# Cross-attention with RoPE, layer norms and a 4-bit dense layer

A Trainium2 kernel in raw Bass, and a series of changes to it. Each change is traced through the code, then its result is given.

Each engine runs its own instruction stream with a loop over two halves of the batch, and each half holds 1024 tokens as eight tiles of 128. SP loads inputs and weights and stores results; PE transposes tiles through the `BK_T` banks and multiplies. For every operand of `products` ACT writes a rounded float32r high part and DVE or Pool the remainder, and `products` adds three of the four cross products. Attention runs as 16 pairs of four units per half, followed by a layer norm and a dense layer whose 4-bit weights DVE unpacks inside `scores`. Counting semaphores order the accesses, with thresholds that grow by a fixed amount per half `hf`.

## The inputs

The reference program's inputs, by name, type and shape:

~~~text
x: float32 [8, 256, 1024]
ctx_4096: float32 [8, 256, 1024]
pos_BxS2: int32 [8, 256]
mask_BxSxS2_ik0: int32 [8, 256, 256]
L0_xattn_Wq: float32 [1024, 4096]
L0_xattn_Wk: float32 [1024, 1024]
L0_xattn_Wv: float32 [1024, 1024]
L0_xattn_Wo: float32 [4096, 1024]
L0_ffn_qweight: int32 [128, 1024]
L0_ffn_qzeros: int32 [8, 128]
L0_ffn_scales: float32 [8, 1024]
L0_ffn_bias: float32 [1024]
~~~

## The kernel

This version passes the check below. Parts that the changes do not touch are left out, as marked.

~~~python
from contextlib import ExitStack
import numpy as np
import concourse.bass as bass
from concourse import mybir
ALU = mybir.AluOpType
ACT = mybir.ActivationFunctionType
F32 = mybir.dt.float32
F32R = mybir.dt.float32r
I32 = mybir.dt.int32
U8 = mybir.dt.uint8
AX = mybir.AxisListType
P = 128
E = 1024
KT = E // P
B, S = 8, 256
H, KVH, D = 32, 8, 128
HD2 = D // 2
HALVES = 2
HB = B // HALVES
T = HB * S
TT = T // P
CH = 2
CB = HB // CH
CT = T // CH
NW = 512
NH = E // NW
PAIRS = H // 2
PU = 4
UNITS = PAIRS * PU
MAX_POS, THETA = 1024, 10000.0
SCALE = float(np.float32(1.0) / np.sqrt(np.float32(D)))
MASKED = float(np.float32(-1e9) * np.sqrt(np.float32(D)))
EPS = 1e-5
BITS = 4
NIB = 32 // BITS
GS = 128
RAW_V = 4
RAW_A = 2 * RAW_V + KVH
RAW_B0 = RAW_A + 2
RAW_C0 = RAW_A + PAIRS * PU
RAWS = RAW_C0 + 2
KVU = 2 * TT + 2 * KVH
K0 = TT
V1 = TT + 2 * KVH
TR_CS, TR_X = 2 * TT, 2 * TT + TT // 2
TR_X2 = TR_X + 2 * TT
TRS = TR_X2 + 2 * TT
WOS = TT * NH
BK_S, BK_Q, BK_T, BK_O, BK_W = 0, 2, 3, 5, 6
def rope_table():
    steps = np.arange(0, D, 2, dtype=np.float32) / np.float32(D)
    inv_freq = np.float32(1) / np.power(THETA, steps.astype(np.float64)).astype(np.float32)
    freqs = np.arange(MAX_POS, dtype=np.float32)[:, None] * inv_freq[None]
    cos = np.cos(freqs.astype(np.float64)).astype(np.float32)
    sin = np.sin(freqs.astype(np.float64)).astype(np.float32)
    return np.concatenate([cos, cos, sin, -sin], axis=1)
def build(nc, x, ctx4, pos, mask, wq, wk, wv, wo, qweight, qzeros, scales, bias, table, ident, out):
# ... lines 58 to 66 left out
    with ExitStack() as stack:
        def sb(name, shape, dt):
            return stack.enter_context(nc.sbuf_tensor(name, shape, dt))
        def sem(name):
            return stack.enter_context(nc.semaphore(name))
        def fori(eng, *span):
            return eng.Fori(*span)
        act_t = sb("act_t", [P, 2 * KT * T], F32R)
# ... lines 75 to 97 left out
        ps = stack.enter_context(nc.psum_tensor("ps", [P, 8, NW], F32))
        k_dram = nc.dram_tensor("k_scratch", [KVH, P, 2, T], F32, kind="Internal").ap()
        v_dram = nc.dram_tensor("v_scratch", [KVH, P, TT, 2, D], F32, kind="Internal").ap()
# ... lines 101 to 114 left out
        gathered = scores[:, :].rearrange("p (t c) -> p t c", t=TT)
        probs_v = probs[:, :].rearrange("p (b q k) -> p b q k", b=CB, q=2)
        normed = [probs[:, :], rope_tmp[:, :, :].rearrange("p a n -> p (a n)")]
        zeros_i = scores[:, 0:E].bitcast(I32)
        w_int = scores[:, E:E + NW].bitcast(I32)
        w_f32 = scores[:, E + NW:E + 2 * NW]
        bias_rows = rope_cos[:, 0:E]
        raw_i = [r[:, :].bitcast(I32) for r in raw]
        ident_in, zero_words_in = sem("ident_in"), sem("zero_words_in")
        pos_in, mask_in, bias_in = sem("pos_in"), sem("mask_in"), sem("bias_in")
        ctx_in = [sem(f"ctx_in{t}") for t in range(TT)]
        x_in = [sem(f"x_in{t}") for t in range(TT)]
        raw_in = [sem(f"raw_in{i}") for i in range(2)]
        table_in = sem("table_in")
        kv_stored = [sem(f"kv_stored{s}") for s in range(4)]
        k_in = [sem(f"k_in{c}") for c in range(CH)]
        v_in = [sem(f"v_in{c}") for c in range(CH)]
        out_stored = [sem(f"out_stored{t}") for t in range(TT)]
        raw_hi, raw_split = sem("raw_hi"), sem("raw_split")
        tr_done, tr_first, tr_second = sem("tr_done"), sem("tr_first"), sem("tr_second")
        idx_ready, idx_step = sem("idx_ready"), sem("idx_step")
# ... lines 136 to 140 left out
        s_done, s_masked, max_done, max_ready = sem("s_done"), sem("s_masked"), sem("max_done"), sem("max_ready")
        exp_done, inv_ready, p_ready = sem("exp_done"), sem("inv_ready"), sem("p_ready")
        pt_done, pt_hi, pt_lo = sem("pt_done"), sem("pt_hi"), sem("pt_lo")
        ot_done, ot_hi, ot_lo = sem("ot_done"), sem("ot_hi"), sem("ot_lo")
        wo_done, wo_added = sem("wo_done"), sem("wo_added")
        z_step, biased = sem("z_step"), sem("biased")
        w_step, w_full, w_hi, w_lo = sem("w_step"), sem("w_full"), sem("w_hi"), sem("w_lo")
        ffn_done, ffn_added = sem("ffn_done"), sem("ffn_added")
        block = stack.enter_context(nc.Block())
        def constant_wait(eng):
            eng.wait_ge(ident_in, 16)
        def products(eng, dst, left, right, n):
            for k in range(n):
                lh, ll = left(k)
                rh, rl = right(k)
                eng.matmul(dst, lh, rh, start=(k == 0), stop=False)
                eng.matmul(dst, lh, rl, start=False, stop=False)
                last = eng.matmul(dst, ll, rh, start=False, stop=(k == n - 1))
            return last
        @block.sync
        def _(sp):
            sp.dma_start(identity[:, :], ident).then_inc(ident_in, 16)
            sp.dma_start(zero_words[:, :],
                         qzeros.rearrange("g (a w) -> g a w", a=1).broadcast_to([KT, P // KT, E // NIB])
                         ).then_inc(zero_words_in, 16)
            with fori(sp, 0, HALVES) as hf:
                def load_raw(i, src):
                    sp.wait_ge(raw_split, hf * RAWS + max(i - 1, 0))
                    dst = raw_i[i % 2] if src.dtype == I32 else raw[i % 2][:, :]
                    if len(src.shape) == 3:
                        dst = dst.rearrange("p (a c) -> p a c", a=src.shape[1])
                    sp.dma_start(dst, src).then_inc(raw_in[i % 2], 16)
                def load_ctx(t):
                    sp.dma_start(rows[:, t, :], c_rows[hf, t]).then_inc(ctx_in[t], 16)
                def store_kv(k):
                    sp.wait_ge(kv_lo, hf * KVU + (k + 1))
                    s = k % 4
                    for part in range(2):
                        src = kv_out[s][:, part, :].bitcast(F32)
                        n, t = (0, k) if k < K0 else (1, k - V1)
                        sp.dma_start(
                            v_dram[4 * n:4 * n + 4, :, t, part, :].rearrange("g p d -> p g d"),
                            src.rearrange("p (g d) -> p g d", d=D)).then_inc(kv_stored[s], 16)
                sp.dma_start(idx[:, :], pos_cols[hf], allow_slow_non_contiguous=True).then_inc(pos_in, 16)
                for t in range(TT):
                    sp.wait_ge(out_stored[t], hf * 16)
                    load_ctx(t)
                    if t < 2:
# ... lines 189 to 195 left out
                def load_x(t):
                    sp.wait_ge(tr_done, hf * TRS + 2 * t + 2)
                    sp.dma_start(rows[:, t, :], x_rows[hf, t]).then_inc(x_in[t], 16)
                load_x(0)
                load_x(1)
                for k in range(K0):
                    store_kv(k)
                    if k + 2 < TT:
                        load_x(k + 2)
                sp.wait_ge(tr_second, hf * TRS + TR_X)
                sp.dma_start(score_i, mask_rows[hf]).then_inc(mask_in, 16)
                load_raw(8, wv_blocks[1, 2])
                load_raw(9, wv_blocks[1, 3])
                load_raw(10, wk_heads[2])
                load_raw(11, wk_heads[3])
                for h in range(KVH):
                    for c in range(CH):
                        k = K0 + 2 * h + c
                        sp.wait_ge(kv_lo, hf * KVU + (k + 1))
                        for part in range(2):
                            sp.dma_start(k_dram[h, :, part, c * CT:(c + 1) * CT],
# ... lines 217 to 221 left out
                def load_kv(c, head, units):
                    if units is not None:
                        sp.wait_ge(ot_done, units)
                    sp.dma_start(k_parts[c].bitcast(F32),
                                 k_dram[head, :, :, c * CT:(c + 1) * CT]).then_inc(k_in[c], 16)
                    sp.dma_start(v_parts[c].bitcast(F32),
                                 v_dram[head, :, c * TT // 2:(c + 1) * TT // 2]).then_inc(v_in[c], 16)
                for s in range(4):
                    sp.wait_ge(kv_stored[s], (hf + 1) * (KVU // 4 * 32))
                load_kv(0, 0, None)
                load_kv(1, 0, None)
                def pair(p, last=False):
                    for u in range(PU):
# ... lines 235 to 240 left out
                        slot = i % 2
                        sp.wait_ge(raw_split, hf * RAWS + p * PU + (i - 1))
                        dst = raw[slot][:, :].rearrange("p (a c) -> p a c", a=src.shape[1])
                        sp.dma_start(dst, src).then_inc(raw_in[slot], 16)
                        if not last and u == 3:
                            load_kv(0, (p + 1) // 2, hf * UNITS + p * PU + 2)
# ... lines 247 to 251 left out
                load_raw(RAW_C0 + 1, scales.rearrange("g (a n) -> g a n", a=1).broadcast_to([KT, P // KT, E]))
                sp.wait_ge(q_rot, (hf + 1) * UNITS)
                sp.dma_start(bias_rows, bias.rearrange("(a n) -> a n", a=1).broadcast_to([P, E])).then_inc(bias_in, 16)
                for t in range(TT):
                    sp.wait_ge(ffn_added, hf * TT * NH + TT + t + 1)
                    sp.dma_start(o_rows[hf, t], rows[:, t, :]).then_inc(out_stored[t], 16)
            for t in range(TT):
                sp.wait_ge(out_stored[t], HALVES * 16)
        @block.tensor
        def _(pe):
            pe.wait_ge(ident_in, 16)
            with fori(pe, 0, HALVES) as hf:
                def transposes(r, tiles):
                    pe.wait_ge(tr_second, hf * TRS + max(r - 1, 0))
                    for i, tile in enumerate(tiles):
                        last = pe.transpose(ps[:, BK_T + r % 2, i * P:(i + 1) * P], tile, identity[:, :])
                    last.then_inc(tr_done, 1)
                def ctx_tile(t):
                    pe.wait_ge(ctx_in[t], hf * 16 + 16)
                    for g in range(2):
                        transposes(2 * t + g, [rows[:, t, (4 * g + i) * P:(4 * g + i + 1) * P] for i in range(4)])
                def norm_tile(r0, t, count):
                    pe.wait_ge(ln_rows, hf * 2 * TT + count)
                    for g in range(2):
                        transposes(r0 + 2 * t + g, [normed[t % 2][:, (4 * g + i) * P:(4 * g + i + 1) * P]
                                                    for i in range(4)])
                def kv_bank(k):
                    pe.wait_ge(kv_lo, hf * KVU + max(k - 1, 0))
                    return ps[:, BK_W + k % 2, :]
                def value_unit(k, t):
                    products(pe, kv_bank(k),
                             lambda i: [act_v[:, part, i, t * P:(t + 1) * P] for part in range(2)],
                             lambda i: [wv_parts[:, i, part, :] for part in range(2)], KT).then_inc(kv_done, 1)
                pe.wait_ge(ffn_added, hf * (TT * NH))
                ctx_tile(0)
                ctx_tile(1)
                pe.wait_ge(raw_split, hf * RAWS + RAW_V)
                for t in range(TT):
                    pe.wait_ge(tr_second, hf * TRS + 2 * t + 2)
# ... lines 291 to 296 left out
                with fori(pe, 0, KVH // 2) as hh:
                    for j in range(2):
                        for c in range(CH):
                            k = K0 + 2 * j + c
                            if c == 0:
                                pe.wait_ge(raw_split, hf * RAWS + hh * 2 + (RAW_B0 - RAW_A) + 7 + j)
                            pe.wait_ge(kv_lo, hf * KVU + hh * 4 + (k - 1))
                            products(pe, ps[:, BK_W + k % 2, :],
                                     lambda i: [wq_parts[:, j, i, part, :] for part in range(2)],
                                     lambda i: [act_v[:, part, i, c * CT:(c + 1) * CT] for part in range(2)],
                                     KT).then_inc(kv_done, 1)
                for t in range(TT):
                    value_unit(V1 + t, t)
                    if t >= 1:
                        norm_tile(TR_X, t - 1, t)
                norm_tile(TR_X, TT - 1, TT)
                def query_unit(v_unit, j, c, weights):
                    pe.wait_ge(raw_split, weights)
                    pe.wait_ge(q_rot, v_unit)
                    products(pe, ps[:, BK_Q, :],
                             lambda i: [wq_parts[:, j, i, part, :] for part in range(2)],
                             lambda i: [act_v[:, part, i, c * CT:(c + 1) * CT] for part in range(2)],
                             KT).then_inc(q_done, 1)
                def output_part(part, first_tile, n, weights, fresh=False):
                    c = first_tile // (TT // CH)
                    pe.wait_ge(raw_split, weights)
                    for i in range(TT // CH):
                        if fresh and i < 2:
                            pe.wait_ge(kv_lo, (hf + 1) * KVU)
                        else:
                            pe.wait_ge(wo_added, part + (i - 1))
                        products(pe, ps[:, BK_W + i % 2, :],
                                 lambda j: [o_parts[:, c, j, l, i * P:(i + 1) * P] for l in range(2)],
                                 lambda j: [wo_parts[:, n, j, l, :] for l in range(2)], 2).then_inc(wo_done, 1)
                def unit(p, u, first=False, last=False):
                    j, c = u % 2, u // 2
                    at = hf * UNITS + p * PU + u
                    pe.wait_ge(q_lo, at + 1)
                    if j == 0:
                        pe.wait_ge(k_in[c], hf * (16 * PAIRS) + p * 16 + 16)
                    for b in range(CB):
                        pe.wait_ge(s_masked, at * 2 if first and u == 0 else at * 2 - 1 + b)
                        for qt in range(2):
                            q0 = b * S + qt * P
# ... lines 341 to 354 left out
                    for b in range(CB):
                        pe.wait_ge(p_ready, at * 2 + b + 1)
                        pe.wait_ge(pt_lo, at * 2 if first and u == 0 else at * 2 + b - 1)
                        for kt in range(2):
                            for qt in range(2):
# ... lines 360 to 372 left out
                    if j == 0:
                        pe.wait_ge(v_in[c], hf * (16 * PAIRS) + p * 16 + 16)
                    pe.wait_ge(ot_lo, at)
                    for b in range(CB):
                        pe.wait_ge(pt_lo, at * 2 + b + 1)
                        last_mm = products(pe, ps[:, BK_O, b * S:(b + 1) * S],
                                           lambda kt: [v_parts[c][:, 2 * b + kt, l, :] for l in range(2)],
                                           lambda kt: [probs_t[:, b, kt, l, :] for l in range(2)], 2)
                    last_mm.then_inc(ot_done, 1)
                pe.wait_ge(tr_second, hf * TRS + TR_X2)
                query_unit(hf * UNITS, 0, 0, hf * RAWS + RAW_A + 1)
                for u in range(PU):
                    unit(0, u, first=True)
                with fori(pe, 1, PAIRS - 1) as p:
                    for u in range(PU):
                        unit(p, u)
                for u in range(PU):
                    unit(PAIRS - 1, u, last=True)
                pe.wait_ge(ot_lo, (hf + 1) * UNITS)
                for n in range(NH):
                    output_part(hf * (PAIRS * WOS) + (PAIRS - 1) * WOS + 8 + 4 * n, TT // 2, n,
                                hf * RAWS + RAW_C0)
                def dense_unit(k, n, t):
                    if t == 0:
                        pe.wait_ge(w_lo, hf * (NH * KT) + (n + 1) * KT)
                    pe.wait_ge(ffn_added, hf * (TT * NH) + max(k - 1, 0))
                    products(pe, ps[:, BK_W + k % 2, :],
                             lambda i: [act_v[:, part, i, t * P:(t + 1) * P] for part in range(2)],
                             lambda i: [w_parts[n][:, i, part, :] for part in range(2)], KT).then_inc(ffn_done, 1)
                pe.wait_ge(pt_lo, (hf + 1) * (UNITS * CB))
                norm_tile(TR_X2, 0, TT + 1)
                norm_tile(TR_X2, 1, TT + 2)
                pe.wait_ge(wo_added, (hf + 1) * (PAIRS * WOS))
                for t in range(TT):
                    pe.wait_ge(tr_second, hf * TRS + TR_X2 + 2 * t + 2)
                    dense_unit(t, 0, t)
                    if t + 2 < TT:
                        norm_tile(TR_X2, t + 2, TT + t + 3)
                for t in range(TT):
                    dense_unit(TT + t, 1, t)
        @block.scalar
        def _(act):
            with fori(act, 0, HALVES) as hf:
                def evacuate(r, cols, first=True):
                    act.wait_ge(tr_done, hf * TRS + r + 1)
                    act.activation(cols, ps[:, BK_T + r % 2, :].rearrange("p (k t) -> p k t", t=P),
                                   ACT.Copy).then_inc(tr_first, 1)
                def tile_hi(r0, t):
                    for g in range(2):
                        evacuate(r0 + 2 * t + g, act_v[:, 0, 4 * g:4 * g + 4, t * P:(t + 1) * P])
                def split_hi(i, dst, before=None, more=0, src_shape=None):
                    if before is not None:
                        act.wait_ge(*before)
                    half_slot = hf * (RAWS // 2 * 16)
                    act.wait_ge(raw_in[i % 2], half_slot + more + (i // 2 + 1) * 16)
                    a = dst.shape[1]
                    act.activation(dst, raw[i % 2][:, :].rearrange("p (a c) -> p a c", a=a),
                                   ACT.Copy).then_inc(raw_hi, 1)
                def split_value(i, n, a, before=None):
                    split_hi(i, wv_parts[:, 2 * a:2 * a + 2, 0, :], before)
                def kv_unit_hi(k, more=0, rotated=False):
                    if k >= 4 or rotated:
                        act.wait_ge(kv_stored[k % 4], hf * (KVU // 4 * 32) + more * 32 + (k // 4) * 32)
                    if rotated:
                        act.wait_ge(k_sum, hf * (2 * KVH) + more * 4 + (k - K0 + 1))
                        act.activation(kv_out[k % 4][:, 0, :], rope_tmp[:, 0, :], ACT.Copy).then_inc(kv_hi, 1)
                    else:
                        act.wait_ge(kv_done, hf * KVU + (k + 1))
                        act.activation(kv_out[k % 4][:, 0, :], ps[:, BK_W + k % 2, :], ACT.Copy).then_inc(kv_hi, 1)
                act.wait_ge(ffn_done, hf * (TT * NH))
                for a in range(RAW_V):
                    split_value(a, 0, a)
                    if a % 2:
                        tile_hi(0, a // 2)
                for i in range(2):
                    split_hi(4 + i, wq_parts[:, i, :, 0, :])
                for t in range(TT):
                    kv_unit_hi(t)
                    if t + 2 < TT:
                        tile_hi(0, t + 2)
                act.wait_ge(biased, hf * TT)
                for g in range(TT // 2):
                    r = TR_CS + g
                    act.wait_ge(tr_done, hf * TRS + r + 1)
                    act.activation(
                        rope_cos[:, 2 * g * P:(2 * g + 2) * P].rearrange("p (t q) -> p t q", t=2),
                        ps[:, BK_T + r % 2, :].rearrange("p (t w q) -> p t w q", t=2, w=2)[:, :, 0, :],
                        ACT.Copy).then_inc(tr_first, 1)
                for a in range(RAW_V):
                    split_value(6 + a, 1, a, (kv_done, hf * KVU + K0))
# ... lines 463 to 475 left out
                def query_hi(count):
                    act.wait_ge(q_sum, count)
                    act.activation(q_parts[:, 0, :], rope_tmp[:, 0, :], ACT.Copy).then_inc(q_hi, 1)
# ... lines 479 to 498 left out
                    def split(v, dst, before):
                        i = RAW_B0 + v
                        split_hi(i, dst, before, more=p * 32)
# ... lines 502 to 525 left out
                for u in range(PU):
                    unit(PAIRS - 1, u, last=True)
                act.wait_ge(ln_var, hf * 2 + 2)
                act.activation(ln_tmp[:, 1, :], ln_tmp[:, 0, :], ACT.Sqrt).then_inc(ln_root, 1)
                def weight_hi(n, i):
                    act.wait_ge(w_full, hf * (NH * KT) + n * KT + i + 1)
                    act.activation(w_parts[n][:, i, 0, :], w_f32, ACT.Copy).then_inc(w_hi, 1)
                for i in range(KT):
                    weight_hi(0, i)
                tile_hi(TR_X2, 0)
                tile_hi(TR_X2, 1)
                act.wait_ge(wo_done, (hf + 1) * (PAIRS * WOS))
                for t in range(TT):
                    if t + 2 < TT:
                        tile_hi(TR_X2, t + 2)
                    weight_hi(1, t)
        @block.vector
        def _(dve):
            with fori(dve, 0, HALVES) as hf:
                def lo(dst, src, hi, sem_, value, done):
                    dve.wait_ge(sem_, value)
                    dve.tensor_tensor(dst, src, hi.bitcast(F32), ALU.subtract).then_inc(done, 1)
                def tile_lo(r0, t):
                    for g in range(2):
                        r = r0 + 2 * t + g
                        lo(act_v[:, 1, 4 * g:4 * g + 4, t * P:(t + 1) * P],
                           ps[:, BK_T + r % 2, :].rearrange("p (k t) -> p k t", t=P),
                           act_v[:, 0, 4 * g:4 * g + 4, t * P:(t + 1) * P],
                           tr_first, hf * TRS + r + 1, tr_second)
                def rotate(bank, t0, done):
                    dve.tensor_tensor(rope_tmp[:, 0, :], ps[:, bank, :], rope_cos[:, t0:t0 + CT], ALU.mult)
                    dve.tensor_tensor(rope_tmp[0:HD2, 1, :], ps[HD2:D, bank, :], rope_sin[HD2:D, t0:t0 + CT],
                                      ALU.mult)
                    dve.tensor_tensor(rope_tmp[HD2:D, 1, :], ps[0:HD2, bank, :], rope_sin[0:HD2, t0:t0 + CT],
                                      ALU.mult).then_inc(done, 1)
                def value_lo(k):
                    lo(kv_out[k % 4][:, 1, :], ps[:, BK_W + k % 2, :], kv_out[k % 4][:, 0, :],
                       kv_hi, hf * KVU + k + 1, kv_lo)
                def tile_stats(t):
                    for n in range(NH):
                        dve.bn_stats(stats[:, t, n, :], rows[:, t, n * NW:(n + 1) * NW]).then_inc(ln_chain, 1)
                def inverse_std(which):
                    before = hf * LN_LINKS + which * (LN_LINKS // 2)
                    constant_wait(dve)
                    dve.wait_ge(ln_chain, before + 2 * TT)
                    for t in range(TT):
                        dve.bn_aggr(mean_var[:, t, :], stats[:, t, :, :]).then_inc(ln_chain, 1)
                    dve.wait_ge(ln_chain, before + 3 * TT)
                    dve.tensor_scalar(ln_tmp[:, 0, :], mean_var[:, :, 1], EPS, None, ALU.add).then_inc(ln_var, 1)
                    dve.wait_ge(ln_root, hf * 2 + which + 1)
                    y, w, v = ln_tmp[:, 2, :], ln_tmp[:, 3, :], ln_tmp[:, 0, :]
                    steps = [
                        lambda: dve.reciprocal(y, ln_tmp[:, 1, :]),
                        lambda: dve.tensor_tensor(w, y, y, ALU.mult),
                        lambda: dve.tensor_tensor(w, w, v, ALU.mult),
                        lambda: dve.tensor_scalar(w, w, -0.5, 1.5, ALU.mult, ALU.add),
                        lambda: dve.tensor_tensor(inv_std[:, :], y, w, ALU.mult),
                    ]
                    for i, step in enumerate(steps):
                        step().then_inc(ln_chain, 1)
                        if i == len(steps) - 1:
                            constant_wait(dve)
                        dve.wait_ge(ln_chain, before + 3 * TT + i + 1)
                def normalize(t, which):
                    if t >= 2:
                        dve.wait_ge(tr_done, hf * TRS + (TR_X, TR_X2)[which] + 2 * (t - 1))
                    dst = normed[t % 2]
                    src = rows[:, t, :]
                    if which:
                        dst = dst.rearrange("p (j r) -> p j r", j=NIB)
                        src = src.rearrange("p (r j) -> p j r", j=NIB)
                    dve.tensor_scalar(dst, src, mean_var[:, t, 0:1], inv_std[:, t:t + 1],
                                      ALU.subtract, ALU.mult).then_inc(ln_rows, 1)
                dve.wait_ge(pos_in, hf * 16 + 16)
                dve.tensor_scalar(idx_neg[:, :], idx[:, :], 0, MAX_POS, ALU.is_lt, ALU.mult).then_inc(idx_step, 1)
                constant_wait(dve)
                dve.wait_ge(idx_step, hf * 2 + 1)
                dve.tensor_tensor(idx[:, :], idx[:, :], idx_neg[:, :], ALU.add).then_inc(idx_step, 1)
                dve.wait_ge(idx_step, hf * 2 + 2)
                dve.tensor_scalar(idx[:, :], idx[:, :], 0, MAX_POS - 1, ALU.max, ALU.min).then_inc(idx_ready, 1)
                for t in range(2):
                    tile_lo(0, t)
                for t in range(TT):
                    value_lo(t)
                    if t + 2 < TT:
                        tile_lo(0, t + 2)
                for g in range(TT // 2):
# ... lines 613 to 633 left out
                dve.wait_ge(mask_in, hf * 16 + 16)
                dve.tensor_scalar(mask_v, score_i, 0, None, ALU.not_equal).then_inc(mask_ready, 1)
                dve.wait_ge(mask_ready, hf + 1)
                dve.memset(scores[:, :], MASKED).then_inc(fill_done, 1)
# ... lines 638 to 648 left out
                def query_products(count, c, first=False):
                    dve.wait_ge(q_done, count)
                    if not first:
                        dve.wait_ge(q_lo, count - 1)
                    rotate(BK_Q, c * CT, q_rot)
                def query_lo(count):
                    lo(q_parts[:, 1, :], rope_tmp[:, 0, :], q_parts[:, 0, :], q_hi, count, q_lo)
                def add_output(k, t, n):
                    dve.wait_ge(wo_done, k + 1)
                    dst = rows[:, t, n * NW:(n + 1) * NW]
                    dve.tensor_tensor(dst, ps[:, BK_W + t % 2, :], dst, ALU.add).then_inc(wo_added, 1)
                def unit(p, u, first=False, last=False):
                    j, c = u % 2, u // 2
                    at = hf * UNITS + p * PU + u
                    for b in range(CB):
                        constant_wait(dve)
                        dve.wait_ge(s_done, at * 2 + b + 1)
                        if not (first and u == 0):
                            dve.wait_ge(exp_done, at * 2 + b - 1)
                        dve.copy_predicated(score_v[:, 2 * c + b, :, :], mask_v[:, 2 * c + b, :, :],
                                            ps[:, BK_S + b, :].rearrange("p (q k) -> p q k", q=2)
                                            ).then_inc(s_masked, 1)
                    for b in range(CB):
                        dve.wait_ge(s_masked, at * 2 + b + 1)
                        dve.tensor_reduce(row_max[:, 2 * b:2 * b + 2], score_v[:, 2 * c + b, :, :], AX.X,
                                          ALU.max).then_inc(max_done, 1)
                    for b in range(CB):
                        dve.wait_ge(max_done, at * 2 + b + 1)
                        dve.tensor_scalar(neg_max[:, 2 * b:2 * b + 2], row_max[:, 2 * b:2 * b + 2], -SCALE, None,
# ... lines 678 to 695 left out
                    lo(o_parts[:, c, j, 1, :], ps[:, BK_O, :], o_parts[:, c, j, 0, :], ot_hi, at + 1, ot_lo)
                dve.wait_ge(tr_second, hf * TRS + TR_X2)
                query_products(hf * UNITS + 1, 0, first=True)
                query_lo(hf * UNITS + 1)
# ... lines 700 to 706 left out
                for n in range(NH):
                    for i in range(4):
                        add_output(hf * (PAIRS * WOS) + (PAIRS - 1) * WOS + 8 + 4 * n + i, TT // 2 + i, n)
                dve.wait_ge(wo_added, (hf + 1) * (PAIRS * WOS))
                for t in range(TT):
                    tile_stats(t)
                inverse_std(1)
                dve.wait_ge(exp_done, (hf + 1) * (UNITS * CB))
                dve.wait_ge(p_ready, (hf + 1) * (UNITS * CB))
                dve.wait_ge(pt_done, (hf + 1) * (UNITS * CB))
                dve.wait_ge(q_lo, (hf + 1) * UNITS)
                for t in range(2):
                    normalize(t, 1)
# ... lines 720 to 727 left out
                dve.wait_ge(raw_in[1], raw_c)
                def weights(n, i):
                    cols = slice(n * NW, (n + 1) * NW)
                    k = hf * (NH * KT) + n * KT + i
                    if n or i:
                        dve.wait_ge(w_lo, k)
                    dve.tensor_scalar(w_int, raw_i[0][:, cols], BITS * i, 2 ** BITS - 1,
                                      ALU.logical_shift_right, ALU.bitwise_and).then_inc(w_step, 1)
                    dve.wait_ge(w_step, k * 2 + 1)
                    dve.tensor_tensor(w_f32, w_int, zeros_i[:, cols], ALU.subtract).then_inc(w_step, 1)
                    dve.wait_ge(w_step, k * 2 + 2)
                    dve.tensor_tensor(w_f32, w_f32, raw[1][:, cols], ALU.mult).then_inc(w_full, 1)
                    lo(w_parts[n][:, i, 1, :], w_f32, w_parts[n][:, i, 0, :], w_hi, k + 1, w_lo)
                for i in range(KT):
                    weights(0, i)
                def add_dense(k, t, n):
                    dve.wait_ge(ffn_done, hf * (TT * NH) + k + 1)
                    if n == 0:
                        dve.wait_ge(biased, hf * TT + t + 1)
                    dst = rows[:, t, n * NW:(n + 1) * NW]
                    dve.tensor_tensor(dst, ps[:, BK_W + k % 2, :], dst, ALU.add).then_inc(ffn_added, 1)
                for t in range(2):
                    tile_lo(TR_X2, t)
                for t in range(TT):
                    if t + 2 < TT:
                        normalize(t + 2, 1)
                        tile_lo(TR_X2, t + 2)
                    add_dense(t, t, 0)
                    weights(1, t)
                for t in range(TT):
                    add_dense(TT + t, t, 1)
        @block.gpsimd
        def _(pool):
            with fori(pool, 0, HALVES) as hf:
                def split_lo(i, dst, hi, more=0):
                    pool.wait_ge(raw_hi, hf * (RAWS - 2) + more + i + 1)
                    a = dst.shape[1]
                    pool.tensor_tensor(dst, raw[i % 2][:, :].rearrange("p (a c) -> p a c", a=a),
                                       hi.bitcast(F32), ALU.subtract).then_inc(raw_split, 1)
                def split_value(i, a):
                    split_lo(i, wv_parts[:, 2 * a:2 * a + 2, 1, :], wv_parts[:, 2 * a:2 * a + 2, 0, :])
                def rope_sum(wait, value, done):
                    pool.wait_ge(wait, value)
                    pool.tensor_tensor(rope_tmp[:, 0, :], rope_tmp[:, 0, :], rope_tmp[:, 1, :],
                                       ALU.add).then_inc(done, 1)
                for a in range(RAW_V):
                    split_value(a, a)
                constant_wait(pool)
                pool.wait_ge(idx_ready, hf + 1)
                pool.wait_ge(w_lo, hf * (NH * KT))
                for t in range(TT):
                    pool.indirect_dma_start(gathered[:, t, :], None, table,
                                            bass.IndirectOffsetOnAxis(ap=idx[:, t:t + 1], axis=0)
                                            ).then_inc(table_in, 16)
                for i in range(2):
                    split_lo(4 + i, wq_parts[:, i, :, 1, :], wq_parts[:, i, :, 0, :])
                for a in range(RAW_V):
                    split_value(6 + a, a)
                with fori(pool, 0, KVH // 2) as hh:
                    for j in range(2):
                        for c in range(CH):
                            n = 2 * j + c
                            rope_sum(k_rot, hf * (2 * KVH) + hh * 4 + n + 1, k_sum)
                        split_lo(10 + j, wq_parts[:, j, :, 1, :], wq_parts[:, j, :, 0, :], more=hh * 2)
                def unit(p, u, first=False, last=False):
                    at = hf * UNITS + p * PU + u
                    def split(v, dst, hi):
                        split_lo(RAW_B0 + v, dst, hi, more=p * PU)
                    if u == 2:
                        split(2 if not last else 1, wo_parts[:, 1, :, 1, :], wo_parts[:, 1, :, 0, :])
                    if u == 3 and not last:
                        split(3, wq_parts[:, 1, :, 1, :], wq_parts[:, 1, :, 0, :])
                    if not (last and u == PU - 1):
                        rope_sum(q_rot, at + 2, q_sum)
                    if u == 0:
                        split(0, wo_parts[:, 0, :, 1, :], wo_parts[:, 0, :, 0, :])
                    if u == 1 and not last:
                        split(1, wq_parts[:, 0, :, 1, :], wq_parts[:, 0, :, 0, :])
                rope_sum(q_rot, hf * UNITS + 1, q_sum)
                for u in range(PU):
                    unit(0, u, first=True)
                with fori(pool, 1, PAIRS - 1) as p:
                    for u in range(PU):
                        unit(p, u)
                for u in range(PU):
                    unit(PAIRS - 1, u, last=True)
                pool.wait_ge(bias_in, hf * 16 + 16)
                for t in range(TT):
                    pool.wait_ge(ln_rows, hf * 2 * TT + TT + t + 1)
                    pool.tensor_tensor(rows[:, t, :], rows[:, t, :], bias_rows, ALU.add).then_inc(biased, 1)
                pool.wait_ge(w_full, (hf + 1) * (NH * KT))
                pool.sem_inc(raw_split, 2)
LN_LINKS = 2 * (3 * TT + 5)
_INS = ["x", "ctx_4096", "pos_BxS2", "mask_BxSxS2_ik0", "L0_xattn_Wq", "L0_xattn_Wk", "L0_xattn_Wv",
        "L0_xattn_Wo", "L0_ffn_qweight", "L0_ffn_qzeros", "L0_ffn_scales", "L0_ffn_bias"]
def kernel(**inputs):
# ... lines 824 to 829 left out
    args = [nc.dram_tensor(name, a.shape, mybir.dt.from_np(a.dtype), kind="ExternalInput").ap()
            for name, a in arrays.items()]
    out = nc.dram_tensor("out", (B, S, E), F32, kind="ExternalOutput").ap()
# ... lines 833 to 836 left out
~~~

## The check

Each version is built for the chip and then run in the instruction-level simulator with its race detector on. The run must end, and the outputs must be finite and agree with the reference within bounds. A version can fail by a data race (a PSUM bank conflict among them), a semaphore race, a deadlock, NaN or inf, wrong values, a read of memory that it has not written, or a refusal by the build. The simulator fills memory that was never written with NaN and refuses most reads of bytes that still belong to an earlier tile.

## Change 1, to the kernel above

~~~diff
--- before.py
+++ after.py
@@ -147,8 +147,6 @@
         w_step, w_full, w_hi, w_lo = sem("w_step"), sem("w_full"), sem("w_hi"), sem("w_lo")
         ffn_done, ffn_added = sem("ffn_done"), sem("ffn_added")
         block = stack.enter_context(nc.Block())
-        def constant_wait(eng):
-            eng.wait_ge(ident_in, 16)
         def products(eng, dst, left, right, n):
             for k in range(n):
                 lh, ll = left(k)
@@ -393,13 +391,11 @@
                     output_part(hf * (PAIRS * WOS) + (PAIRS - 1) * WOS + 8 + 4 * n, TT // 2, n,
                                 hf * RAWS + RAW_C0)
                 def dense_unit(k, n, t):
-                    if t == 0:
-                        pe.wait_ge(w_lo, hf * (NH * KT) + (n + 1) * KT)
-                    pe.wait_ge(ffn_added, hf * (TT * NH) + max(k - 1, 0))
+                    pe.wait_ge(w_lo, hf * (NH * KT) + (n + 1) * KT) if t == 0 else None
+                    pe.wait_ge(ffn_added, hf * (TT * NH) + (k - 1)) if k >= 2 else None
                     products(pe, ps[:, BK_W + k % 2, :],
                              lambda i: [act_v[:, part, i, t * P:(t + 1) * P] for part in range(2)],
                              lambda i: [w_parts[n][:, i, part, :] for part in range(2)], KT).then_inc(ffn_done, 1)
-                pe.wait_ge(pt_lo, (hf + 1) * (UNITS * CB))
                 norm_tile(TR_X2, 0, TT + 1)
                 norm_tile(TR_X2, 1, TT + 2)
                 pe.wait_ge(wo_added, (hf + 1) * (PAIRS * WOS))
@@ -437,6 +433,8 @@
                         act.wait_ge(k_sum, hf * (2 * KVH) + more * 4 + (k - K0 + 1))
                         act.activation(kv_out[k % 4][:, 0, :], rope_tmp[:, 0, :], ACT.Copy).then_inc(kv_hi, 1)
                     else:
+                        if k < 4:
+                            pass
                         act.wait_ge(kv_done, hf * KVU + (k + 1))
                         act.activation(kv_out[k % 4][:, 0, :], ps[:, BK_W + k % 2, :], ACT.Copy).then_inc(kv_hi, 1)
                 act.wait_ge(ffn_done, hf * (TT * NH))
@@ -566,7 +564,6 @@
                         dve.bn_stats(stats[:, t, n, :], rows[:, t, n * NW:(n + 1) * NW]).then_inc(ln_chain, 1)
                 def inverse_std(which):
                     before = hf * LN_LINKS + which * (LN_LINKS // 2)
-                    constant_wait(dve)
                     dve.wait_ge(ln_chain, before + 2 * TT)
                     for t in range(TT):
                         dve.bn_aggr(mean_var[:, t, :], stats[:, t, :, :]).then_inc(ln_chain, 1)
@@ -583,8 +580,6 @@
                     ]
                     for i, step in enumerate(steps):
                         step().then_inc(ln_chain, 1)
-                        if i == len(steps) - 1:
-                            constant_wait(dve)
                         dve.wait_ge(ln_chain, before + 3 * TT + i + 1)
                 def normalize(t, which):
                     if t >= 2:
@@ -598,7 +593,6 @@
                                       ALU.subtract, ALU.mult).then_inc(ln_rows, 1)
                 dve.wait_ge(pos_in, hf * 16 + 16)
                 dve.tensor_scalar(idx_neg[:, :], idx[:, :], 0, MAX_POS, ALU.is_lt, ALU.mult).then_inc(idx_step, 1)
-                constant_wait(dve)
                 dve.wait_ge(idx_step, hf * 2 + 1)
                 dve.tensor_tensor(idx[:, :], idx[:, :], idx_neg[:, :], ALU.add).then_inc(idx_step, 1)
                 dve.wait_ge(idx_step, hf * 2 + 2)
@@ -661,7 +655,6 @@
                     j, c = u % 2, u // 2
                     at = hf * UNITS + p * PU + u
                     for b in range(CB):
-                        constant_wait(dve)
                         dve.wait_ge(s_done, at * 2 + b + 1)
                         if not (first and u == 0):
                             dve.wait_ge(exp_done, at * 2 + b - 1)
@@ -772,7 +765,6 @@
                                        ALU.add).then_inc(done, 1)
                 for a in range(RAW_V):
                     split_value(a, a)
-                constant_wait(pool)
                 pool.wait_ge(idx_ready, hf + 1)
                 pool.wait_ge(w_lo, hf * (NH * KT))
                 for t in range(TT):
~~~

The change deletes every constant_wait on ident_in from DVE and Pool, drops the pt_lo wait ahead of the first norm_tile(TR_X2, ...), and makes dense_unit's ffn_added wait conditional on k >= 2. Two things are to be checked: whether those transposes into the BK_T banks follow the last reads that pt_lo counts, and whether the first two dense_unit calls find their BK_W banks drained.

In `unit`, PE runs `pe.wait_ge(pt_lo, at * 2 + b + 1)` for each b ahead of that b's `BK_O` products. The call `unit(PAIRS - 1, u, last=True)` with u = 3 has at = hf * 64 + 63, so b = 1 waits for hf * 128 + 128. The deleted line asked for (hf + 1) * (64 * 2), the same number. That unit precedes `norm_tile(TR_X2, 0, TT + 1)` in PE's program, so the transposes still follow all the reads that `pt_lo` counts.

For k = 0 and k = 1 the old threshold was hf * 16, which PE already meets at `pe.wait_ge(ffn_added, hf * (TT * NH))` early in its loop body. Inside the half, `output_part` fills banks 6 and 7, and `pe.wait_ge(wo_added, (hf + 1) * (PAIRS * WOS))` demands all 256 `add_output` reads before `dense_unit(0, 0, 0)`. Call k = 2 keeps its wait for hf * 16 + 1.

Behind each deleted `constant_wait` stands a wait of its own: `ln_chain`, `idx_step`, `s_done` or `idx_ready`. The `identity` load is covered by PE's own `pe.wait_ge(ident_in, 16)`.

Verdict: it passes the check.

Result: the version passed the check.

## Change 2, to the kernel above

~~~diff
--- before.py
+++ after.py
@@ -147,8 +147,6 @@
         w_step, w_full, w_hi, w_lo = sem("w_step"), sem("w_full"), sem("w_hi"), sem("w_lo")
         ffn_done, ffn_added = sem("ffn_done"), sem("ffn_added")
         block = stack.enter_context(nc.Block())
-        def constant_wait(eng):
-            eng.wait_ge(ident_in, 16)
         def products(eng, dst, left, right, n):
             for k in range(n):
                 lh, ll = left(k)
@@ -450,7 +448,6 @@
                     kv_unit_hi(t)
                     if t + 2 < TT:
                         tile_hi(0, t + 2)
-                act.wait_ge(biased, hf * TT)
                 for g in range(TT // 2):
                     r = TR_CS + g
                     act.wait_ge(tr_done, hf * TRS + r + 1)
@@ -532,13 +529,10 @@
                     act.activation(w_parts[n][:, i, 0, :], w_f32, ACT.Copy).then_inc(w_hi, 1)
                 for i in range(KT):
                     weight_hi(0, i)
-                tile_hi(TR_X2, 0)
-                tile_hi(TR_X2, 1)
-                act.wait_ge(wo_done, (hf + 1) * (PAIRS * WOS))
-                for t in range(TT):
-                    if t + 2 < TT:
-                        tile_hi(TR_X2, t + 2)
-                    weight_hi(1, t)
+                for t in range(TT):
+                    tile_hi(TR_X2, t)
+                for i in range(KT):
+                    weight_hi(1, i)
         @block.vector
         def _(dve):
             with fori(dve, 0, HALVES) as hf:
@@ -566,7 +560,6 @@
                         dve.bn_stats(stats[:, t, n, :], rows[:, t, n * NW:(n + 1) * NW]).then_inc(ln_chain, 1)
                 def inverse_std(which):
                     before = hf * LN_LINKS + which * (LN_LINKS // 2)
-                    constant_wait(dve)
                     dve.wait_ge(ln_chain, before + 2 * TT)
                     for t in range(TT):
                         dve.bn_aggr(mean_var[:, t, :], stats[:, t, :, :]).then_inc(ln_chain, 1)
@@ -583,8 +576,6 @@
                     ]
                     for i, step in enumerate(steps):
                         step().then_inc(ln_chain, 1)
-                        if i == len(steps) - 1:
-                            constant_wait(dve)
                         dve.wait_ge(ln_chain, before + 3 * TT + i + 1)
                 def normalize(t, which):
                     if t >= 2:
@@ -598,7 +589,6 @@
                                       ALU.subtract, ALU.mult).then_inc(ln_rows, 1)
                 dve.wait_ge(pos_in, hf * 16 + 16)
                 dve.tensor_scalar(idx_neg[:, :], idx[:, :], 0, MAX_POS, ALU.is_lt, ALU.mult).then_inc(idx_step, 1)
-                constant_wait(dve)
                 dve.wait_ge(idx_step, hf * 2 + 1)
                 dve.tensor_tensor(idx[:, :], idx[:, :], idx_neg[:, :], ALU.add).then_inc(idx_step, 1)
                 dve.wait_ge(idx_step, hf * 2 + 2)
@@ -661,7 +651,6 @@
                     j, c = u % 2, u // 2
                     at = hf * UNITS + p * PU + u
                     for b in range(CB):
-                        constant_wait(dve)
                         dve.wait_ge(s_done, at * 2 + b + 1)
                         if not (first and u == 0):
                             dve.wait_ge(exp_done, at * 2 + b - 1)
@@ -753,7 +742,8 @@
                         normalize(t + 2, 1)
                         tile_lo(TR_X2, t + 2)
                     add_dense(t, t, 0)
-                    weights(1, t)
+                for i in range(KT):
+                    weights(1, i)
                 for t in range(TT):
                     add_dense(TT + t, t, 1)
         @block.gpsimd
@@ -772,9 +762,7 @@
                                        ALU.add).then_inc(done, 1)
                 for a in range(RAW_V):
                     split_value(a, a)
-                constant_wait(pool)
                 pool.wait_ge(idx_ready, hf + 1)
-                pool.wait_ge(w_lo, hf * (NH * KT))
                 for t in range(TT):
                     pool.indirect_dma_start(gathered[:, t, :], None, table,
                                             bass.IndirectOffsetOnAxis(ap=idx[:, t:t + 1], axis=0)
~~~

The change removes constant_wait, ACT's biased and wo_done waits and Pool's w_lo wait, and on ACT and DVE moves the second half of the weights behind the tile loop. Two things are to be checked: whether ACT and DVE can meet each other's tr_first, w_full and w_hi waits, and whether the gathers into scores follow the previous half's last use of zeros_i and w_f32.

In iteration t, DVE's `normalize(t + 2, 1)` raises `ln_rows` to the count `TT + t + 3` that `norm_tile` wants. PE reaches that call after `dense_unit(t, 0, t)`, which needs `tr_second` for tile t and t - 1 adds, all from earlier DVE work. ACT's `tile_hi(TR_X2, t + 2)` then raises `tr_first` for `tile_lo`. Nothing in this loop needs a ninth `w_hi` or `w_full`. Afterwards `weights(1, i)` raises `w_full` to 9 + i before its `lo` waits for `w_hi` at 9 + i, and `weight_hi(1, i)` sits between them. So every wait is met. Tiles from 2 on also follow PE's `wo_added` wait, which covers `wo_done`.

The last `lo` of a half waits for ACT's read of `w_f32` and raises `w_lo` to 16. `dense_unit(8, 1, 0)` waits for that 16, and `add_dense` waits for `ffn_done` up to 16. The next half's `idx` steps follow on DVE, whose queue the Trainium skill's PSUM page calls strict FIFO. The gathers wait for their `idx_ready`, so they follow. ACT's opening `ffn_done` wait likewise implies `biased` at 8, through `add_dense(7, 7, 0)`.

Verdict: it passes the check.

Result: the version passed the check.

## Change 3, to the kernel above

This one passes the check and is taken as given; later changes start from it.

~~~diff
--- before.py
+++ after.py
@@ -121,6 +121,7 @@
         bias_rows = rope_cos[:, 0:E]
         raw_i = [r[:, :].bitcast(I32) for r in raw]
         ident_in, zero_words_in = sem("ident_in"), sem("zero_words_in")
+        held = sem("held")
         pos_in, mask_in, bias_in = sem("pos_in"), sem("mask_in"), sem("bias_in")
         ctx_in = [sem(f"ctx_in{t}") for t in range(TT)]
         x_in = [sem(f"x_in{t}") for t in range(TT)]
@@ -147,8 +148,8 @@
         w_step, w_full, w_hi, w_lo = sem("w_step"), sem("w_full"), sem("w_hi"), sem("w_lo")
         ffn_done, ffn_added = sem("ffn_done"), sem("ffn_added")
         block = stack.enter_context(nc.Block())
-        def constant_wait(eng):
-            eng.wait_ge(ident_in, 16)
+        def hold(eng):
+            eng.sem_inc(held, 1)
         def products(eng, dst, left, right, n):
             for k in range(n):
                 lh, ll = left(k)
@@ -566,8 +567,8 @@
                         dve.bn_stats(stats[:, t, n, :], rows[:, t, n * NW:(n + 1) * NW]).then_inc(ln_chain, 1)
                 def inverse_std(which):
                     before = hf * LN_LINKS + which * (LN_LINKS // 2)
-                    constant_wait(dve)
                     dve.wait_ge(ln_chain, before + 2 * TT)
+                    hold(dve)
                     for t in range(TT):
                         dve.bn_aggr(mean_var[:, t, :], stats[:, t, :, :]).then_inc(ln_chain, 1)
                     dve.wait_ge(ln_chain, before + 3 * TT)
@@ -583,9 +584,8 @@
                     ]
                     for i, step in enumerate(steps):
                         step().then_inc(ln_chain, 1)
-                        if i == len(steps) - 1:
-                            constant_wait(dve)
                         dve.wait_ge(ln_chain, before + 3 * TT + i + 1)
+                    hold(dve)
                 def normalize(t, which):
                     if t >= 2:
                         dve.wait_ge(tr_done, hf * TRS + (TR_X, TR_X2)[which] + 2 * (t - 1))
@@ -598,8 +598,8 @@
                                       ALU.subtract, ALU.mult).then_inc(ln_rows, 1)
                 dve.wait_ge(pos_in, hf * 16 + 16)
                 dve.tensor_scalar(idx_neg[:, :], idx[:, :], 0, MAX_POS, ALU.is_lt, ALU.mult).then_inc(idx_step, 1)
-                constant_wait(dve)
                 dve.wait_ge(idx_step, hf * 2 + 1)
+                hold(dve)
                 dve.tensor_tensor(idx[:, :], idx[:, :], idx_neg[:, :], ALU.add).then_inc(idx_step, 1)
                 dve.wait_ge(idx_step, hf * 2 + 2)
                 dve.tensor_scalar(idx[:, :], idx[:, :], 0, MAX_POS - 1, ALU.max, ALU.min).then_inc(idx_ready, 1)
@@ -661,10 +661,10 @@
                     j, c = u % 2, u // 2
                     at = hf * UNITS + p * PU + u
                     for b in range(CB):
-                        constant_wait(dve)
                         dve.wait_ge(s_done, at * 2 + b + 1)
                         if not (first and u == 0):
                             dve.wait_ge(exp_done, at * 2 + b - 1)
+                        hold(dve)
                         dve.copy_predicated(score_v[:, 2 * c + b, :, :], mask_v[:, 2 * c + b, :, :],
                                             ps[:, BK_S + b, :].rearrange("p (q k) -> p q k", q=2)
                                             ).then_inc(s_masked, 1)
@@ -772,9 +772,9 @@
                                        ALU.add).then_inc(done, 1)
                 for a in range(RAW_V):
                     split_value(a, a)
-                constant_wait(pool)
                 pool.wait_ge(idx_ready, hf + 1)
                 pool.wait_ge(w_lo, hf * (NH * KT))
+                hold(pool)
                 for t in range(TT):
                     pool.indirect_dma_start(gathered[:, t, :], None, table,
                                             bass.IndirectOffsetOnAxis(ap=idx[:, t:t + 1], axis=0)
~~~

## Change 4, on top of change 3

~~~diff
--- before.py
+++ after.py
@@ -121,6 +121,7 @@
         bias_rows = rope_cos[:, 0:E]
         raw_i = [r[:, :].bitcast(I32) for r in raw]
         ident_in, zero_words_in = sem("ident_in"), sem("zero_words_in")
+        half_open = sem("half_open")
         held = sem("held")
         pos_in, mask_in, bias_in = sem("pos_in"), sem("mask_in"), sem("bias_in")
         ctx_in = [sem(f"ctx_in{t}") for t in range(TT)]
@@ -164,9 +165,13 @@
             sp.dma_start(zero_words[:, :],
                          qzeros.rearrange("g (a w) -> g a w", a=1).broadcast_to([KT, P // KT, E // NIB])
                          ).then_inc(zero_words_in, 16)
+            for t in range(TT):
+                sp.sem_inc(out_stored[t], 16)
+            sp.sem_inc(raw_split, 1)
+            sp.sem_inc(half_open, 1)
             with fori(sp, 0, HALVES) as hf:
                 def load_raw(i, src):
-                    sp.wait_ge(raw_split, hf * RAWS + max(i - 1, 0))
+                    sp.wait_ge(raw_split, hf * RAWS + 1 + max(i - 1, 0))
                     dst = raw_i[i % 2] if src.dtype == I32 else raw[i % 2][:, :]
                     if len(src.shape) == 3:
                         dst = dst.rearrange("p (a c) -> p a c", a=src.shape[1])
~~~

The change has SP, before its loop, add 16 to each out_stored[t] and 1 to raw_split and half_open, and raises load_raw's raw_split threshold by 1. Two things are to be checked: whether each out_stored[t] wait, in load_ctx's loop and at the end, is met only after the store it stands for, and whether every other raw_split wait counts the splits it needs.

Before `load_ctx(t)` SP waits `sp.wait_ge(out_stored[t], hf * 16)`. In half 1 that is 16, which the new `sem_inc` has already supplied, so the wait is met whether or not half 0's store has finished. The Trainium skill's DMA page names the completion semaphore as the ordering that a kernel author has between two DMAs. The closing wait for 32 is likewise met by 16 plus the first store alone. Both waits come after the end of half 0.

Pool adds 1 to `raw_split` per split, and a = 0 to 3 cover `wv_parts` in pairs of i up to 6:8. PE's `pe.wait_ge(raw_split, hf * RAWS + RAW_V)` still asks for 4, which is now 1 plus three splits. The third split waited for `raw_hi` at 3, ACT's `split_value` with a = 2. PE's `tr_second` wait for 2 covers only `tile_hi(0, 0)`, issued earlier on ACT. Nothing covers ACT's a = 3 write of `wv_parts[:, 6:8, 0, :]`.

`value_unit` walks i = 0 to 7, so the matmul at i = 6 reads that part unordered against ACT's write. It is met first, in half 0's opening value products.

Verdict: it fails with a data race.

Result: the version failed with a data race.

~~~text
RaceCondition: Single-core race (core 0)
READ(parts) without proper synchronization with prior op WRITE(parts) which is Activation instruction #6, but this READ is only synchronized with Activation instructions through #5.
Prior Instruction I-3511 : ACT Activation wait:S[raw_in1]>=R[Activation_tmp_3506] out=[dt.float32r@parts_set+6144:[[16384, 128], [1024, 2], [1, 512]]] in=[dt.float32@raw1_set:[[1024, 128], [1, 1024]], 0, 1, 0] func=ActivationFunctionType.Copy  update:S[raw_hi]++1
Current Instruction I-623 :  PE Matmult out=[dt.float32@ps_set+3072:[[4096, 128], [1, 512]]] in=[dt.float32r@parts_set+6144:[[16384, 128], [1, 512]], dt.float32r@act_t_set+6144:[[16384, 128], [1, 128]]] start_tensor_calc=False stop_tensor_calc=False tile_size=(128, 128) tile_position=(0, 0) 
~~~
